# A change to a kernel

A Trainium2 kernel in raw Bass. Each change is traced through the code before it is run; then its result is given, and at the end why.

## The inputs

From the reference program:

~~~python
kernel_name = 'mk_recurrent_d1_jaxref_r8_1856e0'
~~~

The reference program's inputs, by name, type and shape:

~~~text
L0_attn_x: float32 [2, 1024, 512]
L0_attn_w_qkv: float32 [1536, 512]
L0_attn_b_qkv: float32 [1536]
L0_attn_w_out: float32 [512, 512]
L0_attn_b_out: float32 [512]
L0_ffn_w_gate: float32 [8, 170, 64]
L0_ffn_w_up: float32 [8, 170, 64]
L0_ffn_w_down: float32 [8, 64, 170]
~~~

## The kernel

This version passes the check below. Parts that the changes do not touch are left out, as marked.

~~~python
import concourse.bass as bass
from concourse import mybir
from contextlib import ExitStack
B, S, D, H = 2, 1024, 512, 32
HD = D // H
T = B * S
P = 128
KT = D // P
CH = 512
NCH = T // CH
TT = CH // P
OC = 8
HO, DO = 1366 // OC, D // OC
HID = OC * HO
HT = -(-HID // P)
GRP = HO // 2
EPS = 1e-5
TRIPLES = [(1, 2, 3), (1, 4, 5), (1, 7, 6), (2, 4, 6), (2, 5, 7), (3, 4, 7), (3, 6, 5)]
QH = 4
NQ = H // QH
QUADS = B * NQ
KB = S // P
TERM_Q = [0, 0, 1, 1, 0, 2]
TERM_K = [0, 1, 0, 1, 2, 0]
ROWS_QK = HD * len(TERM_Q)
ROWS_MAX = ROWS_QK + 3
ROWS_ALL = ROWS_MAX + 3
SLOTS = 3
INV_SCALE = 4.0
MASKED = -1.0e9 * INV_SCALE
X_SCALE = 256.0
H_SCALE = 2.0 ** -19
def octonion():
    by = [[None] * OC for _ in range(OC)]
    by[0][0] = (0, 1.0)
    for i in range(1, OC):
        by[i][i] = (0, 1.0)
        by[i][0] = (i, 1.0)
        by[0][i] = (i, -1.0)
    for a, b, c in TRIPLES:
        for x, y, z in ((a, b, c), (b, c, a), (c, a, b)):
            by[z][y] = (x, 1.0)
            by[z][x] = (y, -1.0)
    return by
OCT = octonion()
QK0, V0, GU0, DN0 = 0, 2 * KT, 2 * KT + TT, 2 * KT + TT + 2 * HT
TILES = DN0 + TT
LAST = NCH - 1
LN_AT = [1, 2, 3, 6, 7]
LN_STEPS = 4 + 4 + 1 + 4 + 4
NSIG = 3
def hidden_rows(t):
    return min(P, HID - t * P)
def max_tiles():
    out = []
    for half in range(2):
        for qb in range(4 * half, KB):
            keys = min(CH, P * (qb + 1) - CH * half)
            n = CH // keys
            for h in range(0, QH, n):
                out.append((qb, h, min(n, QH - h), CH * half, keys))
    return out
MRING = 3
MAXT = max_tiles()
NMAX = len(MAXT)
NITEM = NMAX + 1
ROWS_AT = 5
def steps():
    out = []
    for c in range(S // CH):
        out += [(c, [(kb, 0, CH)]) for kb in range(4 * c + 1)]
        out += [(c, [(4 * c + 2, 0, CH - 2 * P)]), (c, [(4 * c + 1, 0, CH - P), (4 * c + 3, CH - P, P)])]
    return out
STEPS = steps()
NST = len(STEPS)
COLS = [sum(w for _, _, w in blocks) for _, blocks in STEPS]
DIAG = [n for n, (c, blocks) in enumerate(STEPS) if blocks[0][0] >= 4 * c]
ENDS = [max(n for n, st in enumerate(STEPS) if st[0] == c) for c in range(S // CH)]
LEAD = 11
PARTS_COST = 900
LAST_PACE = 0.7
LAG = 3
PSLOTS = 5
LATE = [t % SLOTS for t in (QUADS - 3, QUADS - 2)]
def position(u, i):
    if isinstance(u, int) and u == 0:
        at = i - (i > ROWS_AT)
        return at, at % MRING
    if isinstance(u, int) and u == QUADS:
        return QUADS * NITEM - 1, (QUADS * NITEM - 1) % MRING
    return u * NITEM - 1 + i, (i - 1) % MRING
def interleave(first, ahead, lead):
    main = []
    for n in range(NST):
# ... lines 95 to 110 left out
def program(nc, x, w_qkv, b_qkv, w_out, b_out, w_gate, w_up, w_down, alibi, out):
    f32, f32r, bf16, f16 = mybir.dt.float32, mybir.dt.float32r, mybir.dt.bfloat16, mybir.dt.float16
    ALU, ACT, AX = mybir.AluOpType, mybir.ActivationFunctionType, mybir.AxisListType
    q_scr = nc.dram_tensor("q_scr", [B, 3, D, S], bf16, kind="Internal").ap()
    k_scr = nc.dram_tensor("k_scr", [B, 3, D, S], bf16, kind="Internal").ap()
    v_scr = nc.dram_tensor("v_scr", [T, D], f32, kind="Internal").ap()
    g_scr = nc.dram_tensor("g_scr", [T, D], f32, kind="Internal").ap()
    o_scr = nc.dram_tensor("o_scr", [B, 2, NQ, P, CH], f32, kind="Internal").ap()
    r_scr = nc.dram_tensor("r_scr", [B, 2, NQ, QH, CH], f32, kind="Internal").ap()
    xf = x.rearrange("b s d -> (b s) d")
    outf = out.rearrange("b s d -> (b s) d")
    top = ExitStack()
    with top:
        def alloc(stack, name, shape, dt):
            return stack.enter_context(nc.sbuf_tensor(name, shape, dt))
        def sem(name):
            return top.enter_context(nc.semaphore(name))
        psum = top.enter_context(nc.psum_tensor("psum", [P, 8, CH], f32))
        banks = [psum[:, i, :] for i in range(8)]
        identf = alloc(top, "identf", [P, P], f32)
        identb = alloc(top, "identb", [P, P], bf16)
        causal = alloc(top, "causal", [P, P], bf16)
        ones = alloc(top, "ones", [P, P], f32)
        primer = alloc(top, "primer", [P, 16], f32)
        OH = alloc(top, "OH", [P, KT, D], f32r)
        OL = alloc(top, "OL", [P, KT, D], f32r)
        X16 = alloc(top, "X16", [P, 2, KT, CH], f16)
        X16H, X16L = X16[:, 0], X16[:, 1]
        sig_scale = alloc(top, "sig_scale", [P, 1], f32)
        ffn_scale = alloc(top, "ffn_scale", [P, 1], f32)
        ffn = ExitStack()
        top.enter_context(ffn)
        MG = alloc(ffn, "MG", [P, KT, 2, HID], f16)
        MD = alloc(ffn, "MD", [P, HT, D], f16)
        hid = [alloc(ffn, f"hid{i}", [P, CH], f32) for i in range(NSIG)]
# ... lines 146 to 149 left out
        NG, ND = 2 * 2 * OC * DO, OC * HO
        GN = shared[0:GRP, 0:NG].rearrange("p (w g j d) -> p w g j d", w=2, g=2, j=OC)
        DN = shared[:, NG:NG + ND].rearrange("p (j d) -> p j d", j=OC)
        gtern = shared[0:GRP, NG + ND:NG + ND + NG // 2].bitcast(bf16).rearrange("p (w g j d) -> p w g j d", w=2, g=2, j=OC)
        dtern = shared[:, NG + ND + NG // 2:NG + ND + NG // 2 + ND // 2].bitcast(bf16).rearrange("p (j d) -> p j d", j=OC)
        s_const = sem("s_const")
# ... lines 156 to 191 left out
        def evacuated(c, p):
            return c * TILES + TILES + p + 1
        def pe_gated(pe, c, bank, free, beside):
            for t in range(HT):
                for w in range(2):
# ... lines 197 to 204 left out
            for t in range(TT):
# ... lines 206 to 214 left out
                beside(p)
        def act_gated(act, c, bank, beside):
            def high(t):
                n = hidden_rows(t)
                act.wait_ge(evac_done, evacuated(c, GU0 + 2 * t + 1))
                nc.scalar.activation(HHs[0:n, t, :], hid[t % NSIG][0:n], ACT.Identity).then_inc(hh_done, 1)
            for t in range(HT):
                p, n = GU0 + 2 * t, hidden_rows(t)
                act.wait_ge(tile_done, c * TILES + p + 1)
                if t >= NSIG:
                    act.wait_ge(hl_done, c * HT + t - NSIG + 1)
                nc.scalar.activation(hid[t % NSIG][0:n], bank(p)[0:n], ACT.Sigmoid, scale=sig_scale[0:n, 0:1]).then_inc(sig_done, 1)
                if t >= 1:
                    high(t - 1)
                beside(p)
            high(HT - 1)
            for t in range(TT):
                p = DN0 + t
                act.wait_ge(tile_done, c * TILES + p + 1)
                if t >= NSIG:
                    act.wait_ge(evac_done, evacuated(c, p - NSIG))
                nc.scalar.activation(hid[(HT + t) % NSIG][:], bank(p), ACT.Sigmoid, scale=ffn_scale[:, 0:1]).then_inc(sig_done, 1)
                beside(p)
        def dve_gated(dve, c, bank, beside):
            for t in range(HT):
                p, n, h = GU0 + 2 * t, hidden_rows(t), hid[t % NSIG]
                dve.wait_ge(sig_done, c * (HT + TT) + t + 1)
                nc.vector.tensor_tensor(h[0:n], bank(p)[0:n], h[0:n], ALU.mult).then_inc(evac_done, 1)
                beside(p)
                dve.wait_ge(tile_done, c * TILES + p + 2)
# ... lines 245 to 248 left out
            for t in range(TT):
# ... lines 250 to 253 left out
                beside(DN0 + t)
        def pool_gated(pool, c):
            for t in range(HT):
                n = hidden_rows(t)
                pool.wait_ge(hh_done, c * HT + t + 1)
                nc.gpsimd.tensor_tensor(HLs[0:n, t, :], hid[t % NSIG][0:n], HHs[0:n, t, :], ALU.subtract).then_inc(hl_done, 1)
        def sp_gated(sp, c):
            for t in range(TT):
                sp.wait_ge(evac_done, evacuated(c, DN0 + t))
                sp.dma_start(g_scr[bass.ds(c * CH + t * P, P), :], g_stage[t % 2][:]).then_inc(g_stored[t % 2], 16)
        one = ExitStack()
        with one:
            WH = alloc(one, "WH", [P, KT, 3 * D], f32r)
            WL = alloc(one, "WL", [P, KT, 3 * D], f32r)
            XH = alloc(one, "XH", [P, KT, CH], f32r)
            XL = alloc(one, "XL", [P, KT, CH], f32r)
# ... lines 270 to 273 left out
            NMDN = OC // 2 * ND
# ... lines 275 to 295 left out
            NWT = 4 * KT
            NTT = 4
            ACT_DOWN = 6
            TT_AT = [2, 3]
            RING = 6
            def bank_of(p):
                return banks[2 + p % RING]
            def emptied(c, p):
                if p >= RING:
                    return evacuated(c, p - RING)
                before = max(b for b in range(TILES) if b % RING == p % RING)
                return c * TILES + before + 1
            def dve_normalise(dve, c, stage):
# ... lines 309 to 320 left out
                if stage == 2:
                    dve.wait_ge(ln_step, base + 8)
                    nc.vector.tensor_scalar(var_eps[:], moments[:, :, 1], EPS, None, ALU.add).then_inc(ln_step, 1)
                if stage == 3:
                    dve.wait_ge(std_done, c + 1)
                    nc.vector.reciprocal(rstd0[:], std[:]).then_inc(ln_step, 1)
                    dve.wait_ge(ln_step, base + 10)
                    nc.vector.tensor_tensor(newton[:, 0], var_eps[:], rstd0[:], ALU.mult).then_inc(ln_step, 1)
                    dve.wait_ge(ln_step, base + 11)
                    nc.vector.scalar_tensor_tensor(out=newton[:, 1], in0=newton[:, 0], scalar=-0.5, in1=rstd0[:],
                                                   op0=ALU.mult, op1=ALU.mult).then_inc(ln_step, 1)
                    dve.wait_ge(ln_step, base + 12)
                    nc.vector.scalar_tensor_tensor(out=rstd[:], in0=newton[:, 1], scalar=1.5, in1=rstd0[:],
                                                   op0=ALU.add, op1=ALU.mult).then_inc(ln_step, 1)
                if stage == 4:
                    dve.wait_ge(ln_step, base + 13)
                    for t in range(TT):
                        nc.vector.tensor_scalar(xin[:, t, :], xin[:, t, :], moments[:, t, 0:1], rstd[:, t:t + 1],
                                                ALU.subtract, ALU.mult).then_inc(ln_step, 1)
            def act_root(act, c):
                act.wait_ge(ln_step, c * LN_STEPS + 9)
                nc.scalar.activation(std[:], var_eps[:], ACT.Sqrt).then_inc(std_done, 1)
            def pe_transpose(pe, c, kt):
                if kt >= 2:
                    pe.wait_ge(xl_done, c * 2 * KT + 2 * (kt - 1))
                for t in range(TT):
                    last = nc.tensor.transpose(banks[kt % 2][:, t * P:(t + 1) * P], xin[:, t, kt * P:(kt + 1) * P], identf[:])
                last.then_inc(xt_done, 1)
            def act_split(act, c, kt):
                act.wait_ge(xt_done, c * KT + kt + 1)
                nc.scalar.activation(XH[:, kt, :], banks[kt % 2], ACT.Identity).then_inc(xh_done, 1)
                nc.scalar.activation(X16H[:, kt, :], banks[kt % 2], ACT.Identity, scale=X_SCALE).then_inc(xh_done, 1)
            def dve_split(dve, c, kt):
                dve.wait_ge(xh_done, c * 2 * KT + 2 * kt + 2)
                nc.vector.tensor_tensor(XL[:, kt, :], banks[kt % 2], XH[:, kt, :].bitcast(f32), ALU.subtract).then_inc(xl_done, 1)
                nc.vector.scalar_tensor_tensor(out=X16L[:, kt, :], in0=banks[kt % 2], scalar=X_SCALE, in1=X16H[:, kt, :],
                                               op0=ALU.mult, op1=ALU.subtract).then_inc(xl_done, 1)
            def weight(n):
                og, kt = divmod(n, KT)
                if og < 3:
                    return og, kt, WH[:, kt, og * D:(og + 1) * D], WL[:, kt, og * D:(og + 1) * D]
                return og, kt, OH[:, kt, :], OL[:, kt, :]
            def k_of(t):
                return (t * P + hidden_rows(t) - 1) // HO
            block = one.enter_context(nc.Block())
            @block.sync
            def _(sp):
                def load_weight(og):
                    src = w_qkv[og * D:(og + 1) * D, :] if og < 3 else w_out
                    sp.dma_start(wslot[og], src.rearrange("(t p) d -> p t d", p=P)).then_inc(w_loaded[og], 16)
                def store_qkv(c):
                    for m in range(2 * KT):
                        scr = q_scr if m < KT else k_scr
                        sp.wait_ge(q3_done, c * 2 * KT + m + 1)
                        sp.dma_start(scr[bass.ds(c // 2, 1), :, (m % KT) * P:(m % KT + 1) * P, bass.ds(c % 2 * CH, CH)].rearrange("a r p t -> p (a r) t"),
                                     qk_stage[m % 2][:]).then_inc(qk_stored[m % 2], 16)
                    for t in range(TT):
                        sp.wait_ge(evac_done, evacuated(c, V0 + t))
                        sp.dma_start(v_scr[bass.ds(c * CH + t * P, P), :], v_stage[t % 2][:]).then_inc(v_stored[t % 2], 16)
                def chunk(c):
                    sp.wait_ge(xt_done, c * KT + KT)
                    sp.dma_start(xin[:], xf[bass.ds((c + 1) * CH, CH), :].rearrange("(t p) d -> p t d", p=P)).then_inc(x_loaded, 16)
                    store_qkv(c)
                    sp_gated(sp, c)
# ... lines 385 to 396 left out
                for og in range(2, 4):
                    load_weight(og)
                with sp.Fori(0, LAST) as c:
                    chunk(c)
                store_qkv(LAST)
                for i in range(2):
                    sp.wait_ge(qk_stored[i], NCH * KT * 16 + 16)
                    sp.wait_ge(v_stored[i], NCH * TT // 2 * 16 + 16)
            @block.gpsimd
            def _(pool):
                nc.gpsimd.memset(identf[:], 0.0).then_inc(s_const, 1)
                nc.gpsimd.memset(identb[:], 0.0).then_inc(s_const, 1)
                nc.gpsimd.memset(causal[:], 0.0).then_inc(s_const, 1)
                nc.gpsimd.memset(ones[:], 1.0).then_inc(s_const, 1)
                pool.wait_ge(s_const, 4)
                nc.gpsimd.affine_select(out=identf[:], in_=identf[:], compare_op=ALU.not_equal, fill=1.0, base=0,
                                        pattern=[[-1, P]], channel_multiplier=1).then_inc(s_const, 1)
                nc.gpsimd.affine_select(out=identb[:], in_=identb[:], compare_op=ALU.not_equal, fill=1.0, base=0,
                                        pattern=[[-1, P]], channel_multiplier=1).then_inc(s_const, 1)
                nc.gpsimd.affine_select(out=causal[:], in_=causal[:], compare_op=ALU.is_ge, fill=MASKED, base=0,
                                        pattern=[[-1, P]], channel_multiplier=1).then_inc(s_const, 1)
                pool.dma_start(bq_col[:], b_qkv[0:2 * D].rearrange("(t p) -> p t", p=P),
                               allow_slow_non_contiguous=True).then_inc(bias_loaded, 16)
                pool.dma_start(bv_row[:], b_qkv[2 * D:3 * D].partition_broadcast(P)).then_inc(bias_loaded, 16)
                nc.gpsimd.memset(primer[:, 0:1], 0.0).then_inc(evac_done, TILES)
                for i in range(2):
                    for n, ring in enumerate((qk_stored, v_stored, g_stored)):
                        nc.gpsimd.memset(primer[:, 1 + 3 * i + n:2 + 3 * i + n], 0.0).then_inc(ring[i], 16)
                def third(c):
                    for m in range(2 * KT):
                        pool.wait_ge(q2_done, c * 2 * KT + m + 1)
                        nc.gpsimd.tensor_tensor(qk_stage[m % 2][:, 2, :], rest[m % 2][:], qk_stage[m % 2][:, 1, :],
                                                ALU.subtract).then_inc(q3_done, 1)
                third(0)
                pool.wait_ge(mdn_done, OC * OC)
                pool_gated(pool, 0)
                with pool.Fori(1, LAST) as c:
                    third(c)
# ... lines 435 to 437 left out
            def _(act):
                def first(c, behind=lambda m: None):
                    for m in range(2 * KT):
                        act.wait_ge(tile_done, c * TILES + QK0 + m + 1)
                        act.wait_ge(qk_stored[m % 2], c * (KT * 16) + m // 2 * 16 + 16)
                        nc.scalar.activation(qk_stage[m % 2][:, 0, :], bank_of(QK0 + m), ACT.Identity,
                                             bias=bq_col[:, m:m + 1]).then_inc(q1_done, 1)
                        behind(m)
                def copy_ternary(n):
                    w, jq = divmod(n, 2)
                    act.wait_ge(tt_done, n + 1)
                    src = banks[n % 2].bitcast(bf16)[:, 0:OC * (GRP + 1)].rearrange("p (j g o) -> p j g o", g=2, o=GRP + 1)
                    nc.scalar.activation(TTs[:, w, jq * (OC // 2):(jq + 1) * (OC // 2), :].rearrange("p j (g o) -> p j g o", g=2),
                                         src[:, :, :, 0:GRP], ACT.Identity).then_inc(tt_copied, 1)
                def place_down(i):
                    for k in range(OC):
                        j, sign = OCT[k][i]
                        rows = slice(DO * (k % 2), DO * (k % 2 + 1))
                        nc.scalar.mul(MDn[rows, k // 2, i, :], dtern[rows, j, :], sign).then_inc(mdn_done, 1)
                def behind_first(m):
                    if m in TT_AT:
                        for n in range(2):
                            copy_ternary(2 * TT_AT.index(m) + n)
                    if m == KT:
                        act.wait_ge(tern_dn, 1)
                    if m >= KT:
                        place_down(m - KT)
                def beside_of(c):
                    def beside(p):
                        if p == GU0 + 2 * (LN_AT[2] + 1):
                            act_root(act, c + 1)
                        if DN0 <= p < DN0 + 2:
                            act_split(act, c + 1, 2 * (p - DN0))
                            act_split(act, c + 1, 2 * (p - DN0) + 1)
                    return beside
                def high_weight(n):
                    act.wait_ge(wt_done, n + 1)
                    nc.scalar.activation(weight(n)[2], banks[2 + n % RING], ACT.Identity).then_inc(wh_done, 1)
# ... lines 476 to 482 left out
                for w in range(2):
                    nc.scalar.activation(gtern[:, w].rearrange("p g j d -> p (g j d)"), GN[:, w].rearrange("p g j d -> p (g j d)"), ACT.Abs,
                                         accum_out=asum[0:GRP, w:w + 1]).then_inc(asum_done, 1)
                nc.scalar.activation(dtern[0:DO].rearrange("p j d -> p (j d)"), DN[0:DO].rearrange("p j d -> p (j d)"), ACT.Abs,
                                     accum_out=asum[0:DO, 2:3]).then_inc(asum_done, 1)
                for n in range(KT, NWT):
                    high_weight(n)
# ... lines 490 to 494 left out
                def beside(p):
                    t = (p - GU0) // 2
                    if GU0 <= p < DN0:
                        if t >= 1:
                            copy_down(t - 1)
                        if t == HT - 1:
                            copy_down(t)
                    later(p)
                def copy_down(m):
                    rows = hidden_rows(m)
                    act.wait_ge(mdt_done, m + 1)
                    nc.scalar.activation(MD[0:rows, m, :], banks[m % 2][0:rows].bitcast(bf16)[:, 0:D], ACT.Identity).then_inc(md_done, 1)
# ... lines 507 to 512 left out
            def _(dve):
                chain = [0]
                def link(ins):
                    chain[0] += 1
                    ins.then_inc(dve_prep, 1)
                    dve.wait_ge(dve_prep, chain[0])
                def qkv(c, behind=lambda m: None):
                    for m in range(2 * KT):
                        dve.wait_ge(q1_done, c * 2 * KT + m + 1)
                        nc.vector.scalar_tensor_tensor(out=rest[m % 2][:], in0=bank_of(QK0 + m), scalar=bq_col[:, m:m + 1],
                                                       in1=qk_stage[m % 2][:, 0, :], op0=ALU.add, op1=ALU.subtract).then_inc(evac_done, 1)
                        dve.wait_ge(evac_done, evacuated(c, QK0 + m))
                        nc.vector.tensor_copy(qk_stage[m % 2][:, 1, :], rest[m % 2][:]).then_inc(q2_done, 1)
                        behind(m)
                    for t in range(TT):
                        dve.wait_ge(tile_done, c * TILES + V0 + t + 1)
                        dve.wait_ge(v_stored[t % 2], c * (TT // 2 * 16) + t // 2 * 16 + 16)
                        nc.vector.tensor_tensor(v_stage[t % 2][:].rearrange("p (q d h) -> p q h d", q=NQ, h=QH),
                                                bank_of(V0 + t).rearrange("p (q h d) -> p q h d", q=NQ, h=QH),
                                                bv_row[:].rearrange("p (q h d) -> p q h d", q=NQ, h=QH), ALU.add).then_inc(evac_done, 1)
                def beside_of(c):
                    def beside(p):
                        if GU0 <= p < DN0:
                            t, up = divmod(p - GU0, 2)
                            if up and t in LN_AT:
                                dve_normalise(dve, c + 1, LN_AT.index(t))
                            if not up and t == LN_AT[1]:
                                dve.wait_ge(ln_step, (c + 1) * LN_STEPS + 4)
                        if DN0 <= p < DN0 + 2:
                            dve_split(dve, c + 1, 2 * (p - DN0))
                            dve_split(dve, c + 1, 2 * (p - DN0) + 1)
                    return beside
# ... lines 545 to 549 left out
                def low_weight(n):
                    dve.wait_ge(wh_done, n + 1)
                    og, kt, hi, lo = weight(n)
                    nc.vector.tensor_tensor(lo, banks[2 + n % RING], hi.bitcast(f32), ALU.subtract).then_inc(wl_done, 1)
# ... lines 554 to 574 left out
                def place_gate_up(k):
                    for i in range(OC):
                        j, sign = OCT[k][i]
                        rows = slice(DO * (i % 2), DO * (i % 2 + 1))
                        last = nc.vector.tensor_scalar(MG[rows, i // 2, :, k * HO:(k + 1) * HO], TTs[rows, :, j, :], sign, None, ALU.mult)
                    last.then_inc(mg_done, 1)
                def place_down(i):
                    for k in range(OC):
                        j, sign = OCT[k][i]
                        rows = slice(DO * (k % 2), DO * (k % 2 + 1))
                        nc.vector.tensor_scalar(MDn[rows, k // 2, i, :], dtern[rows, j, :], sign, None, ALU.mult).then_inc(mdn_done, 1)
# ... lines 586 to 605 left out
            def _(pe):
                def free(c, p):
                    pe.wait_ge(evac_done, emptied(c, p))
                def qk(c, behind=lambda m: None):
                    pe.wait_ge(xl_done, c * 2 * KT + 2 * KT)
                    for m in range(2 * KT):
                        cols = slice(m * P, (m + 1) * P)
                        free(c, QK0 + m)
                        for kt in range(KT):
                            nc.tensor.matmul(bank_of(QK0 + m), WH[:, kt, cols], XH[:, kt, :], start=(kt == 0), stop=False)
                            nc.tensor.matmul(bank_of(QK0 + m), WH[:, kt, cols], XL[:, kt, :], start=False, stop=False)
                            last = nc.tensor.matmul(bank_of(QK0 + m), WL[:, kt, cols], XH[:, kt, :], start=False, stop=(kt == KT - 1))
                        last.then_inc(tile_done, 1)
                        behind(m)
                def v(c):
                    for t in range(TT):
                        tok, cols = slice(t * P, (t + 1) * P), slice(2 * D, 3 * D)
                        free(c, V0 + t)
                        for kt in range(KT):
                            nc.tensor.matmul(bank_of(V0 + t), XH[:, kt, tok], WH[:, kt, cols], start=(kt == 0), stop=False)
                            nc.tensor.matmul(bank_of(V0 + t), XH[:, kt, tok], WL[:, kt, cols], start=False, stop=False)
                            last = nc.tensor.matmul(bank_of(V0 + t), XL[:, kt, tok], WH[:, kt, cols], start=False, stop=(kt == KT - 1))
                        last.then_inc(tile_done, 1)
                def beside_of(c):
                    def beside(p):
                        if p == DN0:
                            pe.wait_ge(ln_step, c * LN_STEPS + 2 * LN_STEPS)
                        if DN0 <= p < DN0 + 2:
                            pe_transpose(pe, c + 1, 2 * (p - DN0))
                            pe_transpose(pe, c + 1, 2 * (p - DN0) + 1)
                    return beside
                pe.wait_ge(s_const, 7)
                def transpose_weight(n):
                    og, kt, _, _ = weight(n)
                    if og == 0:
                        pe.wait_ge(w0_loaded[kt], 16)
                    elif kt == 0:
                        pe.wait_ge(w_loaded[og], 16)
                    if n >= RING:
                        pe.wait_ge(wl_done, n - RING + 1)
                    for t in range(TT):
                        last = nc.tensor.transpose(banks[2 + n % RING][:, t * P:(t + 1) * P], wslot[og][:, t, kt * P:(kt + 1) * P], identf[:])
                    last.then_inc(wt_done, 1)
                for n in range(KT):
# ... lines 650 to 680 left out
                def transpose_down(m):
                    if m >= 2:
                        pe.wait_ge(md_done, m - 1)
                    dst = banks[m % 2].bitcast(bf16)
                    for k in range(OC // 2):
                        last = nc.tensor.transpose(dst[0:hidden_rows(m), k * P:(k + 1) * P],
                                                   mdn[:, k, m * P:m * P + hidden_rows(m)], identb[:])
                    last.then_inc(mdt_done, 1)
                def beside(p):
                    if GU0 <= p < DN0:
                        t, up = divmod(p - GU0, 2)
                        if not up and t + 1 < HT:
                            pe.wait_ge(mg_done, k_of(t + 1) + 1)
                        if up:
                            if t == 0:
                                pe.wait_ge(mdn_done, OC * OC)
                            transpose_down(t)
                            if t == HT - 1:
                                pe.wait_ge(md_done, HT)
                    later(p)
# ... lines 701 to 708 left out
        two = ExitStack()
        with two:
            ffn.close()
            AH = [alloc(two, f"AH{i}", [P, KT, CH], f32r) for i in range(2)]
            AL = [alloc(two, f"AL{i}", [P, KT, CH], f32r) for i in range(2)]
            chunk_room = [alloc(two, f"chunk_room{i}", [P, KT, CH], f32) for i in range(4)]
            bo_row = alloc(two, "bo_row", [P, D], f32)
            den = alloc(two, "den", [P, NCH, P], f32)
            Qs = [alloc(two, f"Qs{i}", [P, QH, S], bf16) for i in range(SLOTS)]
            Ks = [alloc(two, f"Ks{i}", [P, QH, S], bf16) for i in range(SLOTS)]
            Vs = [alloc(two, f"Vs{i}", [P, KB, 2 * QH * HD], f32) for i in range(SLOTS)]
            probs = [alloc(two, f"probs{i}", [P, QH, CH], f32) for i in range(PSLOTS - 1)]
            probs.append(X16[:].rearrange("p a k t -> p (a k t)").bitcast(f32).rearrange("p (h t) -> p h t", h=QH))
            mx = [alloc(two, f"mx{i}", [P, QH, KB], f32) for i in range(2)]
            mx2 = [alloc(two, f"mx2{i}", [P, QH, KB // 2], f32) for i in range(2)]
            mrest = alloc(two, "mrest", [P, QH * KB], f32)
            mparts = alloc(two, "mparts", [P, 3, QH * KB], bf16)
            mrows = alloc(two, "mrows", [3 * QH * KB, P], bf16)
            osum = [alloc(two, f"osum{i}", [P, CH], f32) for i in range(2)]
            late = [x[i][:].rearrange("p h t -> p (h t)").bitcast(f32).rearrange("p (k t) -> p k t", k=KT) for i in LATE for x in (Qs, Ks)]
            last = [x[(QUADS - 1) % SLOTS][:].rearrange("p h t -> p (h t)").bitcast(f32).rearrange("p (k t) -> p k t", k=KT) for x in (Qs, Ks)]
            num = [chunk_room[0][:], chunk_room[1][:], chunk_room[2][:], probs[2][:]]
            rec = late[2:4]
            gate = late[0:2] + last
            v_room = [Vs[i][:].rearrange("p k c -> p (k c)").rearrange("p (t d) -> p t d", d=D) for i in LATE]
            xhalf = [[x[:, t:t + 2, :] for t in (0, 2)] for x in (chunk_room[3], probs[0], probs[1])]
            xhalf.insert(1, v_room)
            xres = [[x[t // 2][:, t % 2, :] for t in range(TT)] for x in xhalf]
            q_ones = sem("q_ones")
# ... lines 738 to 740 left out
            max_read = sem("max_read")
# ... lines 742 to 764 left out
            NLOAD = 2 * len(TERM_Q) + 2
            MSTEP = 5
# ... lines 767 to 770 left out
            FRING = len(gated_banks)
            early = [(0, i) for i in range(NITEM) if i != ROWS_AT] + [(1, i) for i in range(LEAD)]
            EARLY_FROM, EARLY_GU, EARLY_DN = 6, 3, 5
            def gated_bank(p):
                return gated_banks[(p - GU0) % FRING]
            def early_beside(p):
                def before(p):
                    gu = min(max(p - GU0 - EARLY_FROM, 0), 2 * HT - EARLY_FROM)
                    return gu * EARLY_GU + max(p - DN0, 0) * EARLY_DN
                return early[before(p):] if p == TILES - 1 else early[before(p):before(p + 1)]
            def stack_uses(t, s):
                return ((t - s) // SLOTS + 1) * NLOAD * 16
            block = two.enter_context(nc.Block())
            @block.sync
            def _(sp):
# ... lines 786 to 799 left out
                def maximum(t, s):
                    sp.wait_ge(max_read, position(t + 1, ROWS_AT)[0] + 1 + MRING)
                    sp.dma_start(Qs[s][ROWS_MAX:ROWS_ALL], mrows[:]).then_inc(m_stacked, 16)
                def store(t, c):
                    sp.wait_ge(o_copied, t * 2 + c + 1)
                    sp.dma_start(o_scr[bass.ds(t // NQ, 1), c, bass.ds(t % NQ, 1)].rearrange("a b p t -> p (a b) t"), osum[c][:]
                                 ).then_inc(o_stored[c], 16)
                def step(t, s, ahead, lead):
                    if lead:
                        load(t + 2, (s + 2) % SLOTS, True)
                    store(t - 1, 1)
                    store(t, 0)
                    if ahead:
                        maximum(t + 1, (s + 1) % SLOTS)
# ... lines 814 to 825 left out
                def denominators(c):
                    src = o_scr[c // 2, c % 2].rearrange("q (h x d) t -> x d (q h) t", x=2, d=HD)[1, 0]
                    sp.dma_start(den[:, c, :], src.rearrange("n (a t) -> n a t", t=P)).then_inc(den_loaded, 16)
                def inverted(c):
                    sp.wait_ge(den_done, c + 1)
                    sp.dma_start(r_scr[c // 2, c % 2].rearrange("q h (a t) -> (q h) a t", t=P), den[:, c, :]).then_inc(rec_stored, 16)
                def reciprocals(c):
                    sp.wait_ge(rec_stored, c * 16 + 16)
                    if c >= 2:
                        sp.wait_ge(att_done, (c - 1) * KT)
                    for kt in range(KT):
                        src = r_scr[c // 2, c % 2, 2 * kt:2 * kt + 2].rearrange("u h t -> (u h) t").unsqueeze(1)
                        sp.dma_start(rec[c % 2][:, kt], src.to_broadcast([2 * QH, HD, CH])).then_inc(rec_loaded[c % 2], 16)
                def sums(c):
                    for kt in range(KT):
                        src = o_scr[c // 2, c % 2, 2 * kt:2 * kt + 2].rearrange("u (h x d) t -> x (u h) d t", x=2, d=HD)
                        sp.dma_start(num[c][:, kt], src[0]).then_inc(num_loaded[c], 16)
                def gates(c):
                    sp.dma_start(gate[c], g_scr[c * CH:(c + 1) * CH, :].rearrange("(t p) d -> p t d", p=P)).then_inc(tok_loaded[c], 16)
                def residuals(c):
                    for t in range(0, TT, 2):
                        src = xf[c * CH + t * P:c * CH + (t + 2) * P, :].rearrange("(t p) d -> p t d", p=P)
                        sp.dma_start(xhalf[c][t // 2], src).then_inc(tok_loaded[c], 16)
# ... lines 849 to 857 left out
                step(QUADS - 2, LATE[1], True, False)
                sp.wait_ge(s_filled, (QUADS - 1) * (2 * NST))
                inverted(0)
                reciprocals(0)
# ... lines 862 to 866 left out
                store(QUADS - 1, 0)
                sp.wait_ge(pv_done, (QUADS - 1) * NST + PSLOTS)
                residuals(1)
                sp.wait_ge(o_stored[0], QUADS * 16 + 16)
                denominators(2)
                sums(2)
                store(QUADS - 1, 1)
                inverted(2)
                sp.wait_ge(o_stored[1], QUADS * 16 + 16)
                denominators(3)
                reciprocals(2)
# ... lines 878 to 891 left out
            @block.gpsimd
            def _(pool):
                for n, (ring, count) in enumerate(((exp_done, 2), (max_read, MRING), (pv_done, PSLOTS), (m_stacked, 16),
                                                   (o_stored[0], 16), (o_stored[1], 16))):
                    nc.gpsimd.memset(primer[:, n:n + 1], 0.0).then_inc(ring, count)
                for i in range(SLOTS):
                    nc.gpsimd.memset(Vs[i][:, :, QH * HD:], 1.0).then_inc(v_ones, 1)
                pool_gated(pool, LAST)
                for c in range(NCH - 1):
                    for t in range(TT):
                        pool.wait_ge(gated_done, c * TT + t + 1)
                        nc.gpsimd.tensor_tensor(xres[c][t], gate[c][:, t, :], xres[c][t], ALU.add).then_inc(fin_done, 1)
            @block.scalar
            def _(act):
                def step(t, first, beside=lambda n: None):
                    for n in range(NST):
                        for pair in range(2):
                            act.wait_ge(s_filled, t * (2 * NST) + 2 * n + pair + 1)
                            act.wait_ge(pv_done, t * NST + n + 1)
                            nc.scalar.activation(probs[n % PSLOTS][:, 2 * pair:2 * pair + 2, 0:COLS[n]], s_bank[pair][:, :, 0:COLS[n]],
                                                 ACT.Exp, scale=1.0 / INV_SCALE).then_inc(exp_done, 1)
                        if n == LAG - 1 and not first:
                            copy_out(t - 1, 1, ENDS[1])
                        if n == ENDS[0] + LAG:
                            copy_out(t, 0, ENDS[0])
                        beside(n)
                def copy_out(t, c, n):
                    act.wait_ge(pv_done, t * NST + n + 1 + PSLOTS)
                    act.wait_ge(o_stored[c], t * 16 + 16)
                    nc.scalar.activation(osum[c][:], pv_bank, ACT.Copy).then_inc(o_copied, 1)
                act_gated(act, LAST, gated_bank, lambda p: None)
                def high(c):
                    if c >= 2:
                        act.wait_ge(proj_done, (c - 1) * TT)
                    for kt in range(KT):
                        act.wait_ge(att_done, c * KT + kt + 1)
                        nc.scalar.activation(AH[c % 2][:, kt, :], num[c][:, kt, :], ACT.Copy).then_inc(ah_done, 1)
# ... lines 929 to 932 left out
                step(QUADS - 1, False, lambda n: high(0) if n == NST - 2 else None)
                copy_out(QUADS - 1, 1, ENDS[1])
                for c in range(1, NCH):
                    high(c)
            @block.vector
            def _(dve):
                def read_max(t, i, s):
                    at, bank = position(t, i)
                    dve.wait_ge(max_filled, at + 1)
                    if i == ROWS_AT:
                        dve.wait_ge(m_stacked, t * 16)
                        nc.vector.tensor_copy(mrows[:], m_bank[bank][0:3 * QH * KB, 0:P // 2].bitcast(bf16)).then_inc(max_read, 1)
                        return
                    qb, h, n, k0, keys = MAXT[i - (i > ROWS_AT)]
                    dst = mx[s][:, h:h + n, qb:qb + 1] if k0 == 0 else mx2[s][:, h:h + n, qb - 4:qb - 3]
                    nc.vector.tensor_reduce(dst, m_bank[bank][:, 0:n * keys].rearrange("p (n k) -> p n k", n=n), AX.X, ALU.max
                                            ).then_inc(max_read, 1)
                def parts(t, s):
                    dve.wait_ge(max_read, position(t, NITEM - 1)[0] + 1 + MRING)
                    nc.vector.tensor_tensor(mx[s][:, :, 4:8], mx[s][:, :, 4:8], mx2[s][:], ALU.max).then_inc(max_step, 1)
                    flat = mx[s][:].rearrange("p h q -> p (h q)")
                    dve.wait_ge(max_step, t * MSTEP + 1)
                    nc.vector.tensor_scalar(mparts[:, 0, :], flat, -1.0, None, ALU.mult).then_inc(max_step, 1)
                    dve.wait_ge(max_step, t * MSTEP + 2)
                    nc.vector.scalar_tensor_tensor(out=mrest[:], in0=flat, scalar=-1.0, in1=mparts[:, 0, :], op0=ALU.mult,
                                                   op1=ALU.subtract).then_inc(max_step, 1)
                    dve.wait_ge(max_step, t * MSTEP + 3)
                    nc.vector.tensor_copy(mparts[:, 1, :], mrest[:]).then_inc(max_step, 1)
                    dve.wait_ge(max_step, t * MSTEP + 4)
                    nc.vector.tensor_tensor(mparts[:, 2, :], mrest[:], mparts[:, 1, :], ALU.subtract).then_inc(max_step, 1)
                def beside(p):
                    for t, i in early_beside(p):
                        read_max(t, i, t)
                        if (t, i) == (0, NITEM - 1):
                            parts(0, 0)
                dve_gated(dve, LAST, gated_bank, beside)
                for i in range(LEAD, NITEM):
                    read_max(1, i, 1)
                parts(1, 1)
                with dve.Fori(1, QUADS // 2) as g:
                    for s in range(2):
                        for i in range(NITEM):
                            read_max(g * 2 + s, i, s)
                        parts(g * 2 + s, s)
                read_max(QUADS, ROWS_AT, 0)
                def invert(c):
                    dve.wait_ge(den_loaded, max(c + 1, 2) * 16)
                    nc.vector.reciprocal(den[:, c, :], den[:, c, :]).then_inc(den_done, 1)
                def normalise(c):
                    dve.wait_ge(num_loaded[c], KT * 16)
                    dve.wait_ge(rec_loaded[c % 2], (c // 2 + 1) * KT * 16)
                    for kt in range(KT):
                        nc.vector.tensor_tensor(num[c][:, kt, :], num[c][:, kt, :], rec[c % 2][:, kt, :], ALU.mult).then_inc(att_done, 1)
                def low(c):
                    if c >= 2:
                        dve.wait_ge(proj_done, (c - 1) * TT)
                    for kt in range(KT):
                        dve.wait_ge(ah_done, c * KT + kt + 1)
                        nc.vector.tensor_tensor(AL[c % 2][:, kt, :], num[c][:, kt, :], AH[c % 2][:, kt, :].bitcast(f32), ALU.subtract
                                                ).then_inc(al_done, 1)
                def finish(c):
                    dve.wait_ge(tok_loaded[c], (1 + TT // 2) * 16)
                    for t in range(TT):
                        n = c * TT + t
                        dve.wait_ge(proj_done, n + 1)
                        if n >= 2:
                            dve.wait_ge(gated_done, n - 1)
                        nc.vector.tensor_tensor(osum[t % 2][:], banks[TT * (c % 2) + t], bo_row[:], ALU.add).then_inc(proj_read, 1)
                        dve.wait_ge(proj_read, n + 1)
                        nc.vector.tensor_tensor(gate[c][:, t, :], osum[t % 2][:], gate[c][:, t, :], ALU.mult).then_inc(gated_done, 1)
                        if c == NCH - 1:
                            dve.wait_ge(gated_done, n + 1)
                            nc.vector.tensor_tensor(xres[c][t], gate[c][:, t, :], xres[c][t], ALU.add).then_inc(last_done, 1)
                invert(0)
                invert(1)
# ... lines 1008 to 1014 left out
                for c in range(2):
                    dve.wait_ge(o_stored[c], QUADS * 16 + 16)
                for c in range(NCH):
                    finish(c)
# ... lines 1019 to 1022 left out
            def _(pe):
                def fill_max(t, i, s):
                    at, bank = position(t, i)
                    if i == 0:
                        if isinstance(t, int) and t == 0:
                            pe.wait_ge(q_ones, SLOTS * 16)
                        pe.wait_ge(stacked[s], stack_uses(t, s))
                    pe.wait_ge(max_read, at + 1)
                    if i == ROWS_AT:
                        pe.wait_ge(max_step, t * MSTEP)
                        nc.tensor.transpose(m_bank[bank][0:3 * QH * KB, 0:P // 2].bitcast(bf16), mparts[:].rearrange("p r n -> p (r n)"), identb[:]
                                            ).then_inc(max_filled, 1)
                        return
                    qb, h, n, k0, keys = MAXT[i - (i > ROWS_AT)]
                    masked = k0 + keys == (qb + 1) * P
                    tile = m_bank[bank][:, 0:n * keys].rearrange("p (n k) -> p n k", n=n)
                    for hh in range(n):
                        last = nc.tensor.matmul(tile[:, hh, :], Qs[s][0:ROWS_MAX, h + hh, qb * P:(qb + 1) * P], Ks[s][0:ROWS_MAX, h + hh, k0:k0 + keys],
                                                start=(hh == 0), stop=not masked and hh == n - 1)
                    if masked:
                        last = nc.tensor.matmul(tile[:, :, keys - P:], identb[:], causal[:].unsqueeze(1).to_broadcast([P, n, P]), start=False, stop=True)
                    last.then_inc(max_filled, 1)
                def scores(t, n, pair, s):
                    c, blocks = STEPS[n]
                    pe.wait_ge(exp_done, t * (2 * NST) + 2 * n + pair + 1)
                    for h in range(2):
                        bank = s_bank[pair][:, h, :]
                        for kb, at, cols in blocks:
                            last = nc.tensor.matmul(bank[:, at:at + cols], Ks[s][0:ROWS_ALL, 2 * pair + h, kb * P:(kb + 1) * P],
                                                    Qs[s][0:ROWS_ALL, 2 * pair + h, (c + 1) * CH - cols:(c + 1) * CH], start=(at == 0), stop=n not in DIAG)
                        if n in DIAG:
                            squares = bank.rearrange("p (a q) -> p a q", q=P)[:, 0:blocks[-1][1] // P + 1:max(blocks[-1][1] // P, 1)]
                            last = nc.tensor.matmul(squares, causal[:], identb[:].unsqueeze(1).to_broadcast([P, len(blocks), P]), start=False, stop=True)
                    last.then_inc(s_filled, 1)
                def products(t, n, s):
                    c, blocks = STEPS[n]
                    pe.wait_ge(exp_done, t * (2 * NST) + 2 * n + 2 + 2)
                    if blocks[0][0] == 0 and not (isinstance(t, int) and t == 0 and c == 0):
                        pe.wait_ge(o_copied, t * 2 + c)
                    for kb, at, cols in blocks:
                        for h in range(QH):
                            last = nc.tensor.matmul(pv_bank[32 * h:32 * h + 32, CH - cols:CH], Vs[s][:, kb, h::QH],
                                                    probs[n % PSLOTS][:, h, at:at + cols], start=(kb == 0), stop=(kb == 4 * c + 3))
                    last.then_inc(pv_done, 1)
                def step(t, s, ahead, lead):
                    pe.wait_ge(m_stacked, t * 16 + 32)
                    for kind, a, b in interleave(isinstance(t, int) and t == 0, ahead, lead):
                        if kind == "scores":
                            scores(t, *b, s)
                        elif kind == "products":
                            products(t + a, b, (s + a) % SLOTS)
                        else:
                            fill_max(t + a, b, (s + a) % SLOTS)
                def free(c, p):
                    if p - GU0 >= FRING:
                        pe.wait_ge(evac_done, evacuated(c, p - FRING))
                def beside(p):
                    for t, i in early_beside(p):
                        fill_max(t, i, t)
# ... lines 1082 to 1093 left out
                for c in range(NCH):
                    if c == 1:
                        pe.wait_ge(o_copied, 2 * QUADS)
                        pe.wait_ge(max_read, position(QUADS, ROWS_AT)[0] + 1 + MRING)
                    pe.wait_ge(al_done, c * KT + KT)
                    high, low = AH[c % 2], AL[c % 2]
# ... lines 1100 to 1108 left out
def alibi_parts():
    import numpy as np
    m = np.arange(1, H + 1, dtype=np.float32) * np.float32(8 / H)
    slopes = np.float32(1.0) / np.power(np.float32(2.0), m)
    rest = slopes[:, None] * np.arange(1 - S, 1, dtype=np.float32)[None, :] * np.float32(INV_SCALE)
    parts = []
    for _ in range(3):
        bits = rest.view(np.uint32) & np.uint32(0xFFFF0000)
        parts.append((bits >> 16).astype(np.uint16))
        rest = rest - bits.view(np.float32)
    parts += [np.full((H, S), 0x3F80, np.uint16)] * 3
    return np.ascontiguousarray(np.stack(parts, axis=1))
_INS = ["L0_attn_x", "L0_attn_w_qkv", "L0_attn_b_qkv", "L0_attn_w_out", "L0_attn_b_out", "L0_ffn_w_gate", "L0_ffn_w_up", "L0_ffn_w_down"]
def kernel(**inputs):
# ... lines 1123 to 1127 left out
    args = [nc.dram_tensor(n, a.shape, mybir.dt.from_np(a.dtype), kind="ExternalInput").ap() for n, a in arrays.items()]
    arrays["alibi"] = alibi_parts()
    alibi = nc.dram_tensor("alibi", arrays["alibi"].shape, mybir.dt.uint16, kind="ExternalInput").ap().bitcast(mybir.dt.bfloat16)
    out = nc.dram_tensor("out", (B, S, D), mybir.dt.float32, kind="ExternalOutput").ap()
# ... lines 1132 to 1135 left out
~~~

## The check

Each version is built for the chip and then run in the instruction-level simulator with its race detector on. The run must end, and the outputs must be finite and agree with the reference within bounds. A version can fail by a data race, a semaphore race, a deadlock, NaN or inf, wrong values, a read of memory that it has not written, or a refusal by the build. The simulator fills memory that was never written with NaN and refuses most reads of bytes that still belong to an earlier tile.

## Change 1, to the kernel above

~~~diff
--- before.py
+++ after.py
@@ -28,6 +28,7 @@
 SLOTS = 3
 INV_SCALE = 4.0
 MASKED = -1.0e9 * INV_SCALE
+LOWEST = -3.0e38
 X_SCALE = 256.0
 H_SCALE = 2.0 ** -19
 def octonion():
@@ -130,6 +131,7 @@
         identf = alloc(top, "identf", [P, P], f32)
         identb = alloc(top, "identb", [P, P], bf16)
         causal = alloc(top, "causal", [P, P], bf16)
+        ahead = alloc(top, "ahead", [P, CH], bf16)
         ones = alloc(top, "ones", [P, P], f32)
         primer = alloc(top, "primer", [P, 16], f32)
         OH = alloc(top, "OH", [P, KT, D], f32r)
@@ -408,13 +410,16 @@
                 nc.gpsimd.memset(identb[:], 0.0).then_inc(s_const, 1)
                 nc.gpsimd.memset(causal[:], 0.0).then_inc(s_const, 1)
                 nc.gpsimd.memset(ones[:], 1.0).then_inc(s_const, 1)
-                pool.wait_ge(s_const, 4)
+                nc.gpsimd.memset(ahead[:], 0.0).then_inc(s_const, 1)
+                pool.wait_ge(s_const, 5)
                 nc.gpsimd.affine_select(out=identf[:], in_=identf[:], compare_op=ALU.not_equal, fill=1.0, base=0,
                                         pattern=[[-1, P]], channel_multiplier=1).then_inc(s_const, 1)
                 nc.gpsimd.affine_select(out=identb[:], in_=identb[:], compare_op=ALU.not_equal, fill=1.0, base=0,
                                         pattern=[[-1, P]], channel_multiplier=1).then_inc(s_const, 1)
                 nc.gpsimd.affine_select(out=causal[:], in_=causal[:], compare_op=ALU.is_ge, fill=MASKED, base=0,
                                         pattern=[[-1, P]], channel_multiplier=1).then_inc(s_const, 1)
+                nc.gpsimd.affine_select(out=ahead[:], in_=ahead[:], compare_op=ALU.is_ge, fill=MASKED, base=CH - P,
+                                        pattern=[[-1, CH]], channel_multiplier=1).then_inc(s_const, 1)
                 pool.dma_start(bq_col[:], b_qkv[0:2 * D].rearrange("(t p) -> p t", p=P),
                                allow_slow_non_contiguous=True).then_inc(bias_loaded, 16)
                 pool.dma_start(bv_row[:], b_qkv[2 * D:3 * D].partition_broadcast(P)).then_inc(bias_loaded, 16)
@@ -634,7 +639,7 @@
                             pe_transpose(pe, c + 1, 2 * (p - DN0))
                             pe_transpose(pe, c + 1, 2 * (p - DN0) + 1)
                     return beside
-                pe.wait_ge(s_const, 7)
+                pe.wait_ge(s_const, 9)
                 def transpose_weight(n):
                     og, kt, _, _ = weight(n)
                     if og == 0:
@@ -722,6 +727,7 @@
             mx = [alloc(two, f"mx{i}", [P, QH, KB], f32) for i in range(2)]
             mx2 = [alloc(two, f"mx2{i}", [P, QH, KB // 2], f32) for i in range(2)]
             mrest = alloc(two, "mrest", [P, QH * KB], f32)
+            mshown = [alloc(two, f"mshown{i}", [P, CH], bf16) for i in range(2)]
             mparts = alloc(two, "mparts", [P, 3, QH * KB], bf16)
             mrows = alloc(two, "mrows", [3 * QH * KB, P], bf16)
             osum = [alloc(two, f"osum{i}", [P, CH], f32) for i in range(2)]
@@ -945,6 +951,13 @@
                         return
                     qb, h, n, k0, keys = MAXT[i - (i > ROWS_AT)]
                     dst = mx[s][:, h:h + n, qb:qb + 1] if k0 == 0 else mx2[s][:, h:h + n, qb - 4:qb - 3]
+                    if n == 1 and k0 + keys == (qb + 1) * P:
+                        dve.wait_ge(s_const, 9)
+                        dve.wait_ge(max_read, at - 1 + MRING)
+                        nc.vector.tensor_tensor_reduce(out=mshown[at % 2][:, 0:keys], in0=m_bank[bank][:, 0:keys], in1=ahead[:, CH - keys:], scale=1.0,
+                                                       scalar=LOWEST, op0=ALU.add, op1=ALU.max, accum_out=dst.rearrange("p h q -> p (h q)")
+                                                       ).then_inc(max_read, 1)
+                        return
                     nc.vector.tensor_reduce(dst, m_bank[bank][:, 0:n * keys].rearrange("p (n k) -> p n k", n=n), AX.X, ALU.max
                                             ).then_inc(max_read, 1)
                 def parts(t, s):
@@ -969,11 +982,10 @@
                 for i in range(LEAD, NITEM):
                     read_max(1, i, 1)
                 parts(1, 1)
-                with dve.Fori(1, QUADS // 2) as g:
-                    for s in range(2):
-                        for i in range(NITEM):
-                            read_max(g * 2 + s, i, s)
-                        parts(g * 2 + s, s)
+                for t in range(2, QUADS):
+                    for i in range(NITEM):
+                        read_max(t, i, t % 2)
+                    parts(t, t % 2)
                 read_max(QUADS, ROWS_AT, 0)
                 def invert(c):
                     dve.wait_ge(den_loaded, max(c + 1, 2) * 16)
@@ -1034,7 +1046,7 @@
                                             ).then_inc(max_filled, 1)
                         return
                     qb, h, n, k0, keys = MAXT[i - (i > ROWS_AT)]
-                    masked = k0 + keys == (qb + 1) * P
+                    masked = k0 + keys == (qb + 1) * P and n > 1
                     tile = m_bank[bank][:, 0:n * keys].rearrange("p (n k) -> p n k", n=n)
                     for hh in range(n):
                         last = nc.tensor.matmul(tile[:, hh, :], Qs[s][0:ROWS_MAX, h + hh, qb * P:(qb + 1) * P], Ks[s][0:ROWS_MAX, h + hh, k0:k0 + keys],
~~~

### Trace

1. The hunks, in the diff's order.
 - `LOWEST = -3.0e38`: a new constant.
 - `ahead`: a new top-level SBUF tensor, [128, 512] bf16, 1024 bytes per partition.
 - Pool constants: a fifth memset and a fourth affine_select; the Pool wait on `s_const` goes from 4 to 5.
 - PE: `pe.wait_ge(s_const, 7)` becomes 9.
 - `mshown`: two [128, 512] bf16 tensors in `two`, 2048 bytes together.
 - `read_max`: a new branch with two waits and a `tensor_tensor_reduce` that touches `m_bank`, `ahead`, `mshown`, `mx`/`mx2` and `max_read`.
 - The DVE Fori over `g` becomes a Python loop over t = 2..15.
 - `fill_max`: `masked` now also requires `n > 1`.

2. `s_const` count. The memsets of identf, identb, causal, ones and ahead give 5. The affine_selects of identf, identb, causal and ahead give 4. The total is 9. The Pool wait of 5 can be met only by all five memsets, because the selects follow it. PE and DVE wait for 9, the full total. No printed line still waits for 7.

3. Name `ahead`. The `step(t, s, ahead, lead)` functions of sync and PE shadow it only inside themselves, and neither needs the tensor there. `read_max` takes `(t, i, s)`, so it sees the outer tensor. The printed vector block assigns no `ahead`. The name resolves to the mask.

4. Which items take the branch? `max_tiles` by hand, half 0: qb0 has keys 128, n=4, 1 item; qb1 keys 256, n=2, 2 items; qb2 keys 384, n=1, 4; qb3 keys 512, n=1, 4; qb4..7 keys 512, 16. Half 1: qb4 1 item, qb5 2, qb6 (384) 4, qb7 (512) 4. NMAX = 38 and NITEM = 39. `n == 1 and k0 + keys == (qb + 1) * P` holds for qb2 and qb3 (k0=0) and for qb6 (512+384=896) and qb7 (1024). Half 0's qb4..7 give 512 against 640 and above, so they take the old path, unmasked as before. PE drops the mask matmul under the same condition. Each diagonal item is masked exactly once.

5. Is the mask right? The select keeps 0 where `CH - P + p - col >= 0`. Slice `ahead[:, CH - keys:]` maps local j to col = 512-keys+j, so 0 is kept where j <= keys-128+p. Query qb*128+p may see key k0+j <= qb*128+p, and k0 = (qb+1)*128-keys gives j <= keys-128+p. These are equal. For keys 512 the slice starts at 0, for keys 384 at 128. The width equals `keys` in both cases. All of `ahead` is written by the memset before the select.

6. The PE group without the mask: n = 1, so the single matmul has `start=(hh == 0)` true and `stop` true, and `last.then_inc(max_filled, 1)` sits on it. The 384 or 512 columns that DVE reads are all written by that matmul. Items with n > 1 keep their closing matmul.

7. Operands. in0 is fp32 PSUM and in1 is bf16 SBUF, so there is one PSUM tensor input, within the limit the Trainium skill's PSUM page gives VectorE. Only one tensor input is in SBUF, so the two-quadrant hang of the vector page cannot arise. Out is bf16 in SBUF, 512 wide, sliced to `keys`. `dst.rearrange("p h q -> p (h q)")` merges two size-1 dims into [128, 1] fp32. For k0=512, qb=6 or 7 indexes `mx2` column 2 or 3, in bounds. Does bf16 output trip a low-precision check? The accumulating destination is the fp32 `accum_out`, and bf16 lies only on the discarded elementwise output. The builder's own rule is not printed.

8. Values. Score times 1.0, plus 0 or about -4e9, maximum started at -3.0e38. Column j=0 is always visible, so each row has a real score. Everything is finite: `mshown` holds at most about -4e9 in magnitude, within bf16. The maximum is only subtracted from every score of a row and also divides out of the denominator, so a small rounding difference cancels.

9. `mshown` write after write. The writer at `at` reuses the slot of `at - 2`. `max_read` is primed with MRING = 3 and gains one per item, so `dve.wait_ge(max_read, at - 1 + MRING)` requires at-1 reads complete, positions 0..at-2. First trip: t=0, item 3 (qb2, h0), at=3, waits for 5 = 3 primed + positions 0 and 1. Middle: t=1, i=4, at=38+4=42, waits for 44, meaning positions 0..40. Last: t=15, i=38, at=622, waits for 624, positions 0..620. DVE had already issued those reads, so there is no deadlock. Nothing reads `mshown`.

10. Could the Pool priming and DVE increments meet that wait in different mixes? PE needs `max_read >= at + 1` before filling item 0, so the Pool increment precedes the first `max_filled` and hence every DVE increment. After that only DVE increments. The value identifies the reads.

11. Bank reuse. PE waits for `max_read >= at + 1`, meaning item at-3 is read. The new instruction carries the same single increment, attached to the instruction that reads the bank. Ring order is kept.

12. `mx` ordering. `parts` first waits for `position(t, NITEM-1)[0] + 1 + MRING`, covering every accumulator write. Reuse of `mx[s]` two quads later: `parts` waits for `max_step` t*5+3, after the last reader of `flat`, before its later steps. The step-1 reader of `mx2` was waited for at t*5+1.

13. The unrolled loop. Formerly t = g*2+s for g = 1..7, which is 2..15 with s = t % 2; the new loop is the same. `position` with integer t in 2..15 takes the last return, u*39-1+i, and bank (i-1)%3 agrees with at%3 since 39 is a multiple of 3. Because 39 is odd, `at % 2` changes parity between quads, and it is now a Python integer everywhere the branch runs. Each body wait takes the integer value its symbolic form had. `m_stacked` at ROWS_AT still uses t*16. `read_max(QUADS, ROWS_AT, 0)` is at 623 and follows 622.

14. Space in `two`, bytes per partition. Top: 512+256+256+1024+512+64+24576+8 = 27208. AH, AL and chunk_room 65536; bo_row and den 4096; Qs, Ks, Vs 73728; probs 32768; mx, mx2, mrest, mparts, mrows 960; osum 4096; mshown 2048. That is 183232, total 210440 against about 208 KiB, leaving about 2552. Left-out lines 146 to 149 may hold allocations; the printed ones beside them go on `ffn`, which is closed first. The `one` total cannot be formed, since lines 270 to 295 are partly left out, and its growth is 1024 bytes.

15. `mshown` reuses addresses of `one`, whose block ends before `two` begins. Its offset in `two` is about 177 KB, far past the printed `ffn` tensors, which live on into the second block. `late`, `last` and the X16 view refer to named tensors, so moved addresses do not change them.

16. Weighing. No fault follows from the printed lines. The riskiest new access is the `mshown` rewrite, closed by `dve.wait_ge(max_read, at - 1 + MRING)`. Read-before-write of `ahead` is closed by `dve.wait_ge(s_const, 9)`. What remains is a build refusal, over tight SBUF space or the builder's view of the bf16 output. The forecast is that the version will pass.

Verdict before the run: it passes the check (chance of passing: 77 in 100).

### Result

The version passed the check. It also gave the right result on a Trainium2 chip.

## Why change 1 passed

A near version failed with a data race:

~~~text
RaceCondition: Single-core race (core 0)
WRITE(mshown) without proper synchronization with prior op WRITE(mshown) which is DVE instruction #379, but this WRITE is only synchronized with DVE instructions through #376.
Prior Instruction I-4179 : DVE TENSOR_TENSOR_REDUCE_ADD_MAX wait:S[s_const]>=9 out=[dt.bfloat16@mshown_set:[[512, 128], [1, 384]], dt.float32@mx0_set+2:[[32, 128], [1, 1]]] in=[dt.float32@psum_set+2048:[[4096, 128], [1, 384]], dt.bfloat16@ahead_set+128:[[512, 128], [1, 384]], -300000000000000000000000000000000000000, 1] isa_opcode=174 verify=True op_name=TENSOR_TENSOR_REDUCE_ADD_MAX rd1_en=True subdim=0 shape=CustomDveShape.TTSS imm2=0.0 row=1 perf_max=0 stateful=False 
[cut]
~~~

From that version to this one:

~~~diff
--- before.py
+++ after.py
@@ -728,5 +728,5 @@
             mx2 = [alloc(two, f"mx2{i}", [P, QH, KB // 2], f32) for i in range(2)]
             mrest = alloc(two, "mrest", [P, QH * KB], f32)
-            mshown = alloc(two, "mshown", [P, CH], bf16)
+            mshown = [alloc(two, f"mshown{i}", [P, CH], bf16) for i in range(2)]
             mparts = alloc(two, "mparts", [P, 3, QH * KB], bf16)
             mrows = alloc(two, "mrows", [3 * QH * KB, P], bf16)
@@ -954,5 +954,6 @@
                     if n == 1 and k0 + keys == (qb + 1) * P:
                         dve.wait_ge(s_const, 9)
-                        nc.vector.tensor_tensor_reduce(out=mshown[:, 0:keys], in0=m_bank[bank][:, 0:keys], in1=ahead[:, CH - keys:], scale=1.0,
+                        dve.wait_ge(max_read, at - 1 + MRING)
+                        nc.vector.tensor_tensor_reduce(out=mshown[at % 2][:, 0:keys], in0=m_bank[bank][:, 0:keys], in1=ahead[:, CH - keys:], scale=1.0,
                                                        scalar=LOWEST, op0=ALU.add, op1=ALU.max, accum_out=dst.rearrange("p h q -> p (h q)")
                                                        ).then_inc(max_read, 1)
~~~

The place easiest to break is the discarded output `mshown`, a new write after write on one engine. `MRING = 3` orders too little: PE fills item `at` after `pe.wait_ge(max_read, at + 1)`. So DVE's `max_filled` wait proves only reads through `at - 3`.

The near version had one `mshown` and no further wait. Its message says the later write is synchronized only through DVE #376, while the prior write is #379. Prior instruction I-4179 writes 384 columns and `mx0_set+2`, which is quad 0, qb 2, h 0, at = 3. The later write is likely the next one, at = 4.

Here `mshown[at % 2]` puts neighbours in different tensors, so the last writer of a slot is at - 2 or earlier. `dve.wait_ge(max_read, at - 1 + MRING)` needs at - 1 reads beyond the three primed, so positions 0 to at - 2 are complete. Two buffers without that wait would still leave at - 2 unproved (not run). The Python loop over `t` makes `at % 2` a plain integer.

The deciding rule comes from the message: issue order on DVE does not order two writes. The Trainium skill's VectorE page reports stale same-engine read-after-write, but says nothing of two writes nobody reads. The near version's effect on a chip was not run.

The trace in hindsight. Step 9 decided it: its waits 5, 44 and 624 recount correctly, and it named the access that failed in the near version. Step 14 is false at "Qs, Ks, Vs 73728": `2 * QH * HD` is 128, so Vs takes 12288 bytes and the three take 61440. The `two` total is then 170944, the whole 198152, and about 14,600 bytes remain, not 2552. Step 15's "about 177 KB" should be 164352 bytes; its conclusion stands. The pass settles the doubts of steps 7 and 14 over the bf16 output and the space. The full space sums rested on partly left-out lines.

To carry over. When an added VectorE instruction has a throwaway output, count which earlier write to that scratch its waits prove complete, and compare that distance with the number of scratch buffers.
